# A change to a kernel

A Trainium2 kernel in raw Bass. Each change is traced through the code before it is run; then its result is given, and at the end why.

## The kernel

This version passes the check below. Parts that the changes do not touch are left out, as marked.

~~~python
from contextlib import ExitStack
import concourse.bass as bass
from concourse import mybir
F32 = mybir.dt.float32
F32R = mybir.dt.float32r
ACT = mybir.ActivationFunctionType
ALU = mybir.AluOpType
AX_X = mybir.AxisListType.X
P = 128
SEQS, LEN = 2, 1024
TOKENS = SEQS * LEN
CH = 512
CHUNKS = TOKENS // CH
HALVES = LEN // CH
HEADS, HD = 16, 64
PAIRS = HEADS // 2
STEPS = SEQS * PAIRS
KT = LEN // P
TT = CH // P
EXPERTS = 16
EPAIRS = EXPERTS // 2
# ... lines 22 to 24 left out
MOE_W = {"wg": EPAIRS * P, "wu": EPAIRS * P, "wd": EPAIRS * P, "wc": HALO * P}
# ... lines 26 to 30 left out
SCALE = HD ** -0.5
CW = 128
LO = 32
W_QK = 2 * P
W_V = W_QK + P
# ... lines 36 to 38 left out
    def sb(self, name, shape, dt=F32):
        return self.ctx.enter_context(self.nc.sbuf_tensor(self.tag + name, shape, dt))
    def ps(self, name, shape):
        return self.ctx.enter_context(self.nc.psum_tensor(self.tag + name, shape, F32))
    def sem(self, name):
        return self.ctx.enter_context(self.nc.semaphore(self.tag + name))
class Const:
    pass
def tile(t):
    return slice(t * P, t * P + P)
def first_norm(nc, c, a, x, xn, eps, weights_t, moe_w, sel, head_w, s_in, s_in2, s_head):
    with ExitStack() as ctx:
        at = Place(nc, ctx)
# ... lines 52 to 74 left out
        norm, inverse = ([at.sb(f"{n}{i}", [P, TT]) for i in range(2)] for n in ("norm", "inv"))
# ... lines 76 to 79 left out
        s_fill, s_mean, s_cen, s_sq, s_var, s_sd, s_rs = (
            at.sem(n) for n in ("s_fill", "s_mean", "s_cen", "s_sq", "s_var", "s_sd", "s_rs"))
        s_spread, s_cur, s_logits, s_keep, s_lg, s_whi = (
            at.sem(n) for n in ("s_spread", "s_cur", "s_logits", "s_keep", "s_lg", "s_whi"))
# ... lines 84 to 92 left out
        with nc.Block() as block:
            @block.sync
            def _(sp):
                for i in range(2):
                    sp.dma_start(x[:, i, :], a["x"][:, i * CH:i * CH + CH]).then_inc(s_in, 16)
                sp.dma_start(c.ident[:, :], a["ident"]).then_inc(s_in, 16)
# ... lines 99 to 105 stand in the diff
                    sp.dma_start(t[:, :], a[n]).then_inc(s_raw, 16)
                sp.dma_start(sel_raw[:, :], a["sel"]).then_inc(s_raw, 16)
                for n, t in head_w.items():
                    sp.dma_start(t[:, :], a[n]).then_inc(s_head, 16)
            @block.gpsimd
            def _(pool):
# ... lines 112 to 132 left out
            def _(pe):
                pe.wait_ge(s_fill, 1)
                pe.wait_ge(s_in, 16 * 3)
                for first in (0, 2):
# ... lines 137 to 143 stand in the diff
                    for i in both:
                        pe.wait_ge(s_sq, i + 1)
                        for t in range(TT):
# ... lines 147 to 248 left out
def head_attention(nc, c, a, xn, w, s_head, mlp_w, s_mlp):
    BLK = 128
    BLOCKS = TOKENS // BLK
    GROUPS = 4
    G = 8
    PER_BLOCK = BLK // (GROUPS * G)
    TURNS = BLOCKS * PER_BLOCK
    with ExitStack() as ctx:
        at = Place(nc, ctx, "ha_")
        wq, wkv, wo = (w[n][:, :].rearrange("k (h n) -> k h n", n=P) for n in ("wq0", "wkv0", "wo0"))
# ... lines 259 to 264 left out
        total = [at.sb(f"total{i}", [P, GROUPS]) for i in range(4)]
        rtotal = [at.sb(f"rtotal{i}", [P, GROUPS]) for i in range(4)]
        ex = [at.sb(f"ex{i}", [P, GROUPS, P]) for i in range(4)]
        prob = [at.sb(f"prob{i}", [P, GROUPS, P]) for i in range(4)]
# ... lines 269 to 271 left out
        pj_ps = [at.ps(f"pj_ps{i}", [P, 4, BLK]) for i in range(2)]
        s_ps = [at.ps(f"s_ps{i}", [P, GROUPS, P]) for i in range(2)]
        v_ps, p_ps = at.ps("v_ps", [P, GROUPS, P]), at.ps("p_ps", [P, GROUPS, P])
        o_ps, y_ps = at.ps("o_ps", [P, GROUPS, G * PAIRS]), at.ps("y_ps", [P, BLK])
        s_pj, s_pjout = at.sem("s_pj"), at.sem("s_pjout")
# ... lines 277 to 293 left out
        with nc.Block() as block:
# ... lines 295 to 442 left out
            def _(pool):
                for t in range(TURNS):
                    if t >= 4:
                        pool.wait_ge(s_pturn, t - 3)
                    pool.wait_ge(s_rt, t + 1)
# ... lines 448 to 454 stand in the diff
        g_ps, u_ps, w_ps = ([at.ps(f"{n}{i}", [P, CH]) for i in range(2)] for n in ("g_ps", "u_ps", "w_ps"))
        y_ps, n_ps = at.ps("y_ps", [P, CH]), at.ps("n_ps", [P, CH])
        x_hi, x_lo = ([at.sb(f"xm_{part}{i}", [P, HALO + CH], F32R) for i in range(2)] for part in ("hi", "lo"))
        sg, su = ([at.sb(f"{n}{i}", [P, CH]) for i in range(2)] for n in ("sg", "su"))
        RING = 4
        h = [at.sb(f"h{i}", [P, CH]) for i in range(RING)]
        h_hi, h_lo = ([at.sb(f"h{i}{part}", [P, CH], F32R) for i in range(RING)] for part in ("hi", "lo"))
        own, gate, res, new = (at.sb(n, [P, CH]) for n in ("own", "gate", "res", "new"))
        centred, squares, rsquares = (at.sb(n, [P, CH]) for n in ("n1cen", "n1sq", "r1sq"))
        norm, inverse, rnorm, rclip, rinverse = (at.sb(n, [P, TT]) for n in ("n1norm", "n1inv", "r1norm", "r1clip", "r1inv"))
        s_g, s_u, s_w, s_sg, s_su, s_h, s_hhi, s_hlo, s_y = (
            at.sem(n) for n in ("s_g", "s_u", "s_w", "s_sg", "s_su", "s_h", "s_hhi", "s_hlo", "s_y"))
        s_xhi, s_xlo, s_w8, s_own, s_sum, s_gate, s_gated, s_new = (
# ... lines 468 to 480 stand in the diff
            return n // EPAIRS - 1, NORMS[slice(*NORMS_AT[n % EPAIRS])]
        def hi_lo(w, e):
            return [t[:, tile(e)] for t in moe_w[w]]
# ... lines 484 to 487 left out
        with nc.Block() as block:
            @block.tensor
            def _(pe):
                def product(to, w, e, k, cut, first, last):
                    hi, lo = hi_lo(w, e)
# ... lines 493 to 561 left out
            def _(act):
                act.activation(x_hi[0][:, :], xn[:, 0, :], ACT.Copy).then_inc(s_xhi, 1)
                for n in range(END):
# ... lines 565 to 582 left out
                    for name in names:
# ... lines 584 to 589 left out
                        elif name == "sd":
                            act.wait_ge(s_var, kn + 1)
                            act.activation(norm[:, :], n_ps[:, 0:TT], ACT.Sqrt, bias=eps[:, :]).then_inc(s_sd, 1)
                        elif name == "rsq":
                            act.wait_ge(s_xn, kn + 1)
                            act.activation(rsquares[:, :], xn[:, kn, now], ACT.Square).then_inc(s_rsq, 1)
# ... lines 596 to 601 stand in the diff
                dve.wait_ge(s_xhi, 1)
                dve.tensor_tensor(x_lo[0][:, :], xn[:, 0, :], x_hi[0][:, :].bitcast(F32), ALU.subtract).then_inc(s_xlo, 1)
                for n in range(END):
# ... lines 605 to 615 left out
                    for name in names:
# ... lines 617 to 636 left out
                        elif name == "rclip":
                            dve.wait_ge(s_rsd, kn + 1)
                            dve.tensor_scalar(rclip[:, :], rnorm[:, :], RMS_EPS, None, ALU.max).then_inc(s_rclip, 1)
                        elif name == "rrs":
                            dve.wait_ge(s_rclip, kn + 1)
                            dve.reciprocal(rinverse[:, :], rclip[:, :]).then_inc(s_rrs, 1)
                        elif name == "xr":
                            dve.wait_ge(s_gcol, 1)
# ... lines 645 to 650 stand in the diff
                        dve.wait_ge(s_w8, k + 1)
                        dve.tensor_tensor(own[:, :], xn[:, k, now], w_ps[0][:, :], ALU.mult).then_inc(s_own, 1)
            @block.gpsimd
            def _(pool):
                for n in range(END):
                    k, e = at_chunk(n)
                    t = n - 1
                    if 0 <= t < ALL:
                        r = t % RING
                        if t >= RING:
                            pool.wait_ge(s_y, t - RING + 1)
                        pool.wait_ge(s_hhi, t + 1)
                        pool.tensor_tensor(h_lo[r][:, :], h[r][:, :], h_hi[r][:, :].bitcast(F32), ALU.subtract)\
                            .then_inc(s_hlo, 1)
                    if e == 2 and k + 1 < CHUNKS:
# ... lines 666 to 980 stand in the diff
        w_hi = {n: at.sb(f"{n}_hi", list(t.shape), F32R) for n, t in raw.items()}
        w_lo = {n: at.sb(f"{n}_lo", list(t.shape), F32R) for n, t in raw.items()}
        x_hi, x_lo = (at.sb(n, [P, CH], F32R) for n in ("x_hi", "x_lo"))
        act_hi, act_lo = ([[at.sb(f"act{i}{m}{part}", [P, CH], F32R) for m in range(HT)] for i in range(3)]
                          for part in ("hi", "lo"))
        RING = 3
# ... lines 987 to 989 left out
        BANKS = 7
        bank = [at.ps(f"bank{i}", [P, CH]) for i in range(BANKS + 1)]
        s_hi_w, s_lo_w = at.sem("s_hi_w"), at.sem("s_lo_w")
        s_full = [at.sem(f"s_full{i}") for i in range(BANKS)]
        s_sg, s_t, s_a, s_hi, s_hi_a, s_lo = (at.sem(n) for n in ("s_sg", "s_t", "s_a", "s_hi", "s_hi_a", "s_lo"))
# ... lines 995 to 1000 left out
        def use(k, layer, m, second=0):
# ... lines 1002 to 1012 left out
        with nc.Block() as block:
# ... lines 1014 to 1019 left out
                def bank_free(b, n):
                    if n == 0:
                        return
                    k, layer, m, second = used((n - 1) * BANKS + b)
                    if layer:
                        pe.wait_ge(s_a, k * 2 * HT + (layer - 1) * HT + m + 1)
                    elif second:
                        pe.wait_ge(s_t, k * HT + m + 1)
                    else:
                        pe.wait_ge(s_sg, k * HT + m + 1)
# ... lines 1030 to 1098 left out
            def _(dve):
# ... lines 1100 to 1107 left out
                for k in range(CHUNKS + 1):
# ... lines 1109 to 1139 left out
                    for layer in (1, 2):
                        for m in range(HT):
# ... lines 1142 to 1148 left out
                            hi = act_hi[layer][m]
# ... lines 1150 to 1154 left out
            def _(sp):
                for k in range(CHUNKS):
                    sp.wait_ge(s_fin, k + 1)
                    sp.dma_start(out[:, k * CH:k * CH + CH], fin[:, :]).then_inc(s_store, 16)
                sp.wait_ge(s_store, 16 * CHUNKS)
def two_layers(nc, a, out):
    with ExitStack() as ctx:
# ... lines 1162 to 1168 stand in the diff
        c.cols = at.sb("cols", [P, 2 + 4 * HT + 1 + 1])
# ... lines 1170 to 1175 stand in the diff
        with ExitStack() as first_layer:
            one = Place(nc, first_layer)
            weights_t = one.sb("weights_t", [CW, CHUNKS, CH], F32R)
            moe_w = {n: [one.sb(f"{n}_{part}", [P, size], F32R) for part in ("hi", "lo")] for n, size in MOE_W.items()}
            sel = one.sb("sel", [CW, (EPAIRS + 1) * P], F32R)
            head_w = {n: one.sb("head_" + n, [P, size]) for n, size in HEAD_W.items()}
# ... lines 1182 to 1189 stand in the diff
    import concourse.bacc as bacc
    from concourse.bass_utils import run_bass_kernel_spmd
# ... lines 1192 to 1232 left out
    sel = np.zeros((CW, EPAIRS + 1, P), f)
    for e in range(EXPERTS):
        rows = [e, LO + e] if e < EXPERTS - 1 else [EXPERTS]
# ... lines 1236 to 1256 left out
~~~

## The check

Each version is built for the chip and then run in the instruction-level simulator with its race detector on. The run must end, and the outputs must be finite and agree with the reference within bounds. A version can fail by a data race, a semaphore race, a deadlock, NaN or inf, wrong values, a read of memory that it has not written, or a refusal by the build. The simulator fills memory that was never written with NaN and refuses most reads of bytes that still belong to an earlier tile.

## Change 1, to the kernel above

~~~diff
--- before.py
+++ after.py
@@ -99,7 +99,6 @@
                 for i in range(2, CHUNKS):
                     sp.dma_start(x[:, i, :], a["x"][:, i * CH:i * CH + CH]).then_inc(s_in2, 16)
                 sp.dma_start(c.cols[:, :], a["cols"]).then_inc(s_in2, 16)
-                sp.dma_start(c.diag[:, :], a["diag"]).then_inc(s_in2, 16)
                 sp.dma_start(rw[:, :], a["rw"]).then_inc(s_l, 16)
                 sp.dma_start(rb[:, :, :], a["rb"].rearrange("p (t n) -> p t n", t=TT)).then_inc(s_l, 16)
                 for n, t in raw.items():
@@ -137,7 +136,7 @@
                     both = (first, first + 1)
                     for i in both:
                         if i == 2:
-                            pe.wait_ge(s_in2, 16 * 4)
+                            pe.wait_ge(s_in2, 16 * 3)
                         if i >= 2:
                             pe.wait_ge(s_cur, i - 1)
                         pe.matmul(n_ps[i % 2][:, :], c.mean[:, :], x[:, i, :], start=True, stop=True).then_inc(s_mean, 1)
@@ -448,7 +447,7 @@
                     pool.tensor_tensor(prob[t % 4][:, :, :], ex[t % 4][:, :, :],
                                        rtotal[t % 4][:, :].unsqueeze(2).to_broadcast([P, GROUPS, P]), ALU.mult)\
                         .then_inc(s_norm, 1)
-def moe_ffn(nc, c, x, xn, xr, eps, weights_t, moe_w, sel):
+def moe_ffn(nc, c, x, xn, xr, xr_hi, xr_lo, eps, weights_t, moe_w, sel):
     with ExitStack() as ctx:
         at = Place(nc, ctx)
         gcol = at.sb("gcol", [P, 1])
@@ -468,13 +467,13 @@
             at.sem(n) for n in ("s_xhi", "s_xlo", "s_w8", "s_own", "s_sum", "s_gate", "s_gated", "s_new"))
         s_mean, s_cen, s_sq, s_var, s_sd, s_rs, s_spread, s_xn = (
             at.sem(n) for n in ("s_mean", "s_cen", "s_sq", "s_var", "s_sd", "s_rs", "s_spread", "s_xn"))
-        s_rsq, s_rvar, s_rsd, s_rclip, s_rrs, s_rspread, s_xr = (
-            at.sem(n) for n in ("s_rsq", "s_rvar", "s_rsd", "s_rclip", "s_rrs", "s_rspread", "s_xr"))
+        s_rsq, s_rvar, s_rsd, s_rclip, s_rrs, s_rspread, s_xr, s_xrhi, s_xrlo = (
+            at.sem(n) for n in ("s_rsq", "s_rvar", "s_rsd", "s_rclip", "s_rrs", "s_rspread", "s_xr", "s_xrhi", "s_xrlo"))
         s_gcol = at.sem("s_gcol")
         ALL = CHUNKS * EPAIRS
         NORMS = ("sum", "gate", "gated", "new", "mean", "cen", "sq", "var", "sd", "rs", "spread", "xn",
-                 "rsq", "rvar", "rsd", "rclip", "rrs", "rspread", "xr")
-        NORMS_AT = ((), (0, 2), (2, 4), (4, 7), (7, 10), (10, 13), (13, 16), (16, 19))
+                 "rsq", "rvar", "rsd", "rclip", "rrs", "rspread", "xr", "xr_hi", "xr_lo")
+        NORMS_AT = ((), (0, 2), (2, 4), (4, 7), (7, 10), (10, 13), (13, 16), (16, 21))
         def norms(n):
             if n < EPAIRS or n % EPAIRS == 0:
                 return 0, ()
@@ -596,6 +595,9 @@
                         elif name == "rsd":
                             act.wait_ge(s_rvar, kn + 1)
                             act.activation(rnorm[:, :], n_ps[:, 0:TT], ACT.Sqrt).then_inc(s_rsd, 1)
+                        elif name == "xr_hi":
+                            act.wait_ge(s_xr, kn + 1)
+                            act.activation(xr_hi[:, kn, :], xr[:, kn, :], ACT.Copy).then_inc(s_xrhi, 1)
             @block.vector
             def _(dve):
                 dve.tensor_scalar(gcol[:, :], c.cols[:, 1:2], 1.0, float(P) ** 0.5, ALU.add, ALU.mult).then_inc(s_gcol, 1)
@@ -645,6 +647,10 @@
                             dve.wait_ge(s_rspread, kn + 1)
                             dve.scalar_tensor_tensor(out=xr[:, kn, :], in0=xn[:, kn, now], scalar=gcol[:, :], in1=n_ps[:, :],
                                                      op0=ALU.mult, op1=ALU.mult).then_inc(s_xr, 1)
+                        elif name == "xr_lo":
+                            dve.wait_ge(s_xrhi, kn + 1)
+                            dve.tensor_tensor(xr_lo[:, kn, :], xr[:, kn, :], xr_hi[:, kn, :].bitcast(F32), ALU.subtract)\
+                               .then_inc(s_xrlo, 1)
                     if n < ALL and e == EPAIRS - 1:
                         if k:
                             dve.wait_ge(s_sum, k)
@@ -666,315 +672,334 @@
                         pool.wait_ge(s_xhi, k + 2)
                         pool.tensor_tensor(x_lo[(k + 1) % 2][:, :], xn[:, k + 1, :], x_hi[(k + 1) % 2][:, :].bitcast(F32),
                                            ALU.subtract).then_inc(s_xlo, 1)
-def attention(nc, c, a, xr):
+def attention(nc, c, a, xr, xr_hi, xr_lo):
     with ExitStack() as ctx:
         at = Place(nc, ctx)
-        w_cur = at.sb("w_cur", [P, 2, W_V])
-        wo_cur = at.sb("wo_cur", [P, 2, P])
-        q_a, k_a, q_b, k_b = (at.sb(n, [P, 2, 2, LEN], F32R) for n in ("q_a", "k_a", "q_b", "k_b"))
-        own_rows = [slice(0, HD), slice(HD, P)]
-        other_rows = [slice(HD, P), slice(0, HD)]
+        w_raw = at.sb("w_raw", [P, PAIRS, W_V])
+        w_hi, w_lo = (at.sb(n, [P, PAIRS, W_QK], F32R) for n in ("w_hi", "w_lo"))
+        wo = at.sb("wo", [P, PAIRS, P])
+        diag = at.sb("diag_all", [P, LEN])
+        q_hi, q_lo, k_hi, k_lo = (at.sb(n, [P, 2, LEN], F32R) for n in ("q_hi", "q_lo", "k_hi", "k_lo"))
+        q_max = at.sb("q_max", [P, LEN], F32R)
+        minus = at.sb("minus", [P, P], F32R)
         v_cur = at.sb("v_cur", [P, 2, KT, P])
-        RING = 8
-        prob = at.sb("prob", [P, RING, CH])
+        RING = 6
+        prob = at.sb("prob", [P, RING, 2, CH])
         acc = at.sb("acc", [P, HALVES, 2, CH])
         mx_part = at.sb("mx_part", [P, 2, KT, 2])
-        mx_row = at.sb("mx_row", [P, 2, KT])
-        rden = at.sb("rden", [P, HALVES, CH])
-        o_n = at.sb("o_n", [P, HALVES, CH])
-        st_ps, mx_ps, o_ps, pj_ps = (at.ps(n, [P, 2, CH]) for n in ("st_ps", "mx_ps", "o_ps", "pj_ps"))
-        s_qfill, s_kfill = at.sem("s_qfill"), at.sem("s_kfill")
-        s_w, s_wo = ([at.sem(f"{n}{i}") for i in range(2)] for n in ("s_w", "s_wo"))
-        s_pj = [at.sem(f"s_pj{i}") for i in range(2)]
-        s_st, s_exp, s_mx, s_mxr = (at.sem(n) for n in ("s_st", "s_exp", "s_mx", "s_mxr"))
-        s_pv, s_acc = at.sem("s_pv"), at.sem("s_acc")
-        s_hi, s_lo, s_v, s_row = (at.sem(n) for n in ("s_hi", "s_lo", "s_v", "s_row"))
-        s_den, s_rcp, s_on, s_out = (at.sem(n) for n in ("s_den", "s_rcp", "s_on", "s_out"))
+        mx_row = at.sb("mx_row", [P, 2, HD])
+        o_sum, rden, o_n = (at.sb(n, [P, HALVES, CH]) for n in ("o_sum", "rden", "o_n"))
+        st_ps = at.ps("st_ps", [P, 2, 2, CH])
+        mx_ps = at.ps("mx_ps", [P, 2, CH])
+        o_ps, pj_ps = at.ps("o_ps", [P, CH]), at.ps("pj_ps", [P, CH])
+        s_fill, s_rowfill, s_w, s_wo, s_whi, s_wlo = (
+            at.sem(n) for n in ("s_fill", "s_rowfill", "s_w", "s_wo", "s_whi", "s_wlo"))
+        s_pj = at.sem("s_pj")
+        s_st, s_exp, s_acc, s_pv = (at.sem(n) for n in ("s_st", "s_exp", "s_acc", "s_pv"))
+        s_mx, s_mxr, s_row, s_max = (at.sem(n) for n in ("s_mx", "s_mxr", "s_row", "s_max"))
+        s_hi, s_lo, s_v, s_den, s_osum, s_rcp, s_on, s_out = (
+            at.sem(n) for n in ("s_hi", "s_lo", "s_v", "s_den", "s_osum", "s_rcp", "s_on", "s_out"))
+        BATCHES = 8
+        ADDS = 14
+        RCPS = 4
         QK = (("qk", 0, 0), ("qk", 1, 0), ("qk", 1, 1), ("qk", 0, 1))
-        RCPS = 4
-        ADDS = 28
-        slots = [[] for _ in range(48)]
-        for place, u in zip((0, 4, 7, 11), QK):
-            slots[place].append(u)
-        for half, place in ((0, 27), (1, 3)):
-            slots[place].append(("den", half))
-            for n in range(RCPS):
-                slots[place + 1 + 2 * n].append(("rcp", half, n))
-            slots[place + 9].append(("norm", half))
-            slots[place + 12].append(("out", half))
-        for half, place in enumerate((17, 19)):
-            slots[place].append(("v", half))
-        for n, place in enumerate([i for i in range(9, 48) if i not in (30, 34, 35)][:32]):
-            slots[place].append(("mx", n))
-        for h, place in enumerate((36, 46)):
-            slots[place].append(("tr", h))
-        mx_tiles = [(h, i, 0) for h in range(2) for i in range(TT)]
-        mx_tiles += [(h, i, 1) for h in range(2) for i in range(TT)]
-        mx_tiles += [(h, i, keys) for h in range(2) for i in range(TT, KT) for keys in range(2)]
-        def stands(u, m):
-            if u[0] in ("qk", "v", "tr", "mx"):
-                return -1 <= m < STEPS - 1
-            return 0 <= m - u[1] < STEPS
-        turns = [(u, m) for m in range(-1, STEPS + 1) for slot in slots for u in slot
-                 if u[0] in ("qk", "v", "tr", "den", "out") and stands(u, m)]
+        BEFORE = (QK[0], QK[1], QK[2], ("tr", 1), ("out", 1), QK[3], ("v", 0), ("tr", 0))
+        AFTER = {1: ("den", 1), 2: ("out", 0), 5: ("den", 0), 6: ("v", 1)}
+        AHEAD = {**{u: 1 for u in QK}, ("v", 0): 1, ("v", 1): 1, ("tr", 0): 1, ("tr", 1): 0, ("den", 0): 0,
+                 ("den", 1): -1, ("out", 0): -1, ("out", 1): -1}
+        MX = [(i, keys) for first in (0, TT) for keys in range(2) for i in range(first, first + TT)]
+        def before(m, b):
+            q = m + AHEAD[BEFORE[b]]
+            return (q, BEFORE[b]) if 0 <= q < STEPS else None
+        def after(m, b):
+            if b not in AFTER:
+                return None
+            q = m + AHEAD[AFTER[b]]
+            return (q, AFTER[b]) if 0 <= q < STEPS else None
+        turns = [u for m in range(-1, STEPS + 1) for b in range(BATCHES) for u in (before(m, b), after(m, b)) if u]
         turn_of = {turn: n for n, turn in enumerate(turns)}
-        def bank(u, m):
-            n = turn_of[u, m]
-            return n % 2, n // 2
-        def here(slot, m):
-            return [u for u in slots[slot] if stands(u, m)]
+        def maximum(m, b, second):
+            n = 2 * (BATCHES * (m + 1) + b - 3) + second
+            return (n // 16, n % 16) if 0 <= n < 16 * STEPS else None
         def half_of(half):
             return slice(half * CH, half * CH + CH)
+        def rows(h):
+            return slice(HD * h, HD * h + HD)
+        def chunk(q, half):
+            return q // PAIRS * HALVES + half
         with nc.Block() as block:
             @block.sync
             def _(sp):
-                def load(p):
-                    if p >= 2:
-                        i, n = bank(("v", 1), p - 3)
-                        sp.wait_ge(s_pj[i], n + 1)
-                    sp.dma_start(w_cur[:, p % 2, :], a["w1"][p % PAIRS, :, :]).then_inc(s_w[p % 2], 16)
-                    if p >= 2:
-                        i, n = bank(("out", 1), p - 1)
-                        sp.wait_ge(s_pj[i], n + 1)
-                    sp.dma_start(wo_cur[:, p % 2, :], a["wo1"][p % PAIRS, :, :]).then_inc(s_wo[p % 2], 16)
-                for p in range(STEPS):
-                    load(p)
+                for p in range(PAIRS):
+                    sp.dma_start(w_raw[:, p, :], a["w1"][p, :, :]).then_inc(s_w, 16)
+                sp.dma_start(diag[0:KT, :], a["diag"]).then_inc(s_wo, 16)
+                sp.dma_start(diag[HD:HD + KT, :], a["diag"]).then_inc(s_wo, 16)
+                for p in range(PAIRS):
+                    sp.dma_start(wo[:, p, :], a["wo1"][p, :, :]).then_inc(s_wo, 16)
             @block.tensor
             def _(pe):
-                def pv(m, s):
-                    half, j = s // KT, s % KT
-                    pe.wait_ge(s_exp, 32 * m + 2 * s + 2)
-                    if j == 0 and m >= 1:
-                        pe.wait_ge(s_on, 2 * (m - 1) + half + 1)
-                    for h in range(2):
-                        mm = pe.matmul(o_ps[64 * h:64 * h + 64, half, :], v_cur[:, m % 2, j, HD * h:HD * h + HD],
-                                       prob[:, (2 * s + h) % RING, :], start=(j == 0), stop=(j == KT - 1),
-                                       skip_group_check=True)
-                    mm.then_inc(s_pv, 1)
-                def bank_free(u, m):
-                    n = turn_of[u, m] - 2
-                    if n < 0:
+                def bank_free(turn):
+                    if turn == 0:
                         return
-                    old, m_old = turns[n]
-                    if old[0] == "qk":
-                        pe.wait_ge(s_lo, 10 * (m_old + 1) + 2 * QK.index(old) + 2)
-                    elif old[0] == "tr":
-                        pe.wait_ge(s_lo, 10 * (m_old + 1) + 9 + old[1])
-                    elif old[0] == "v":
-                        pe.wait_ge(s_v, 2 * (m_old + 1) + old[1] + 1)
-                    elif old[0] == "den":
-                        pe.wait_ge(s_den, 2 * (m_old - old[1]) + old[1] + 1)
+                    q, u = turns[turn - 1]
+                    if u[0] == "qk":
+                        pe.wait_ge(s_lo, 4 * q + QK.index(u) + 1)
+                    elif u[0] == "tr":
+                        pe.wait_ge(s_max, 2 * q + u[1] + 1)
+                    elif u[0] == "v":
+                        pe.wait_ge(s_v, 2 * q + u[1] + 1)
+                    elif u[0] == "den":
+                        pe.wait_ge(s_den, 2 * q + u[1] + 1)
                     else:
-                        pe.wait_ge(s_out, 2 * (m_old - old[1]) + old[1] + 1)
-                def unit(u, m):
-                    nxt = (m + 1) % 2
-                    i, n = bank(u, m)
-                    bank_free(u, m)
-                    out = pj_ps[:, i, :]
+                        pe.wait_ge(s_out, 2 * q + u[1] + 1)
+                def unit(q, u):
+                    bank_free(turn_of[q, u])
+                    p = q % PAIRS
                     if u[0] == "qk":
                         _, t, half = u
-                        if u == QK[0]:
-                            pe.wait_ge(s_w[nxt], 16 * ((m + 1) // 2 + 1))
-                        mm = pe.matmul(out, w_cur[:, nxt, tile(t)], xr[:, (m + 1) // PAIRS * HALVES + half, :],
-                                       start=True, stop=True)
+                        if u == QK[0] and q < PAIRS:
+                            pe.wait_ge(s_wlo, q + 1)
+                        hi, lo = xr_hi[:, chunk(q, half), :], xr_lo[:, chunk(q, half), :]
+                        pe.matmul(pj_ps[:, :], w_hi[:, p, tile(t)], hi, start=True, stop=False)
+                        pe.matmul(pj_ps[:, :], w_hi[:, p, tile(t)], lo, start=False, stop=False)
+                        mm = pe.matmul(pj_ps[:, :], w_lo[:, p, tile(t)], hi, start=False, stop=True)
                     elif u[0] == "v":
-                        for i_v in range(TT):
-                            mm = pe.matmul(out[:, tile(i_v)], xr[:, (m + 1) // PAIRS * HALVES + u[1], tile(i_v)],
-                                           w_cur[:, nxt, W_QK:W_V], start=True, stop=True)
+                        for i in range(TT):
+                            mm = pe.matmul(pj_ps[:, tile(i)], xr[:, chunk(q, u[1]), tile(i)], w_raw[:, p, W_QK:W_V],
+                                           start=True, stop=True)
                     elif u[0] == "tr":
-                        pe.wait_ge(s_row, 2 * (m + 1) + u[1] + 1)
-                        mm = pe.transpose(out[0:KT, 0:P], mx_row[:, u[1], :], c.ident[:, :])
+                        pe.wait_ge(s_row, 2 * q + u[1] + 1)
+                        mm = pe.transpose(pj_ps[:, 0:P], mx_row[:, :, :].rearrange("p h i -> p (h i)"), c.ident[:, :])
                     elif u[0] == "den":
-                        q, half = m - u[1], u[1]
-                        pe.wait_ge(s_acc, ADDS * q + 14 * (half + 1))
+                        half = u[1]
+                        pe.wait_ge(s_acc, ADDS * q + 7 * (half + 1))
                         for h in range(2):
-                            mm = pe.matmul(out[64 * h:64 * h + 64, :], c.ones[:, 0:64], acc[:, half, h, :],
+                            mm = pe.matmul(pj_ps[rows(h), :], c.ones[:, 0:HD], acc[:, half, h, :],
                                            start=True, stop=True, skip_group_check=True)
                     else:
-                        q, half = m - u[1], u[1]
-                        pe.wait_ge(s_wo[q % 2], 16 * (q // 2 + 1))
+                        half = u[1]
+                        if q == 0 and half == 0:
+                            pe.wait_ge(s_wo, 16 * (2 + PAIRS))
                         pe.wait_ge(s_on, 2 * q + half + 1)
-                        mm = pe.matmul(out, wo_cur[:, q % 2, :], o_n[:, half, :], start=True, stop=True)
-                    mm.then_inc(s_pj[i], 1)
-                def maxima(n, m):
-                    h, i, keys = mx_tiles[n]
-                    nxt = (m + 1) % 2
-                    if n in (0, 8, 16):
-                        pe.wait_ge(s_lo, 10 * (m + 1) + {0: 4, 8: 6, 16: 8}[n])
-                    if n >= 2 or m >= 0:
-                        pe.wait_ge(s_mxr, 32 * (m + 1) + n - 1)
-                    pe.matmul(mx_ps[:, n % 2, :], q_a[:, nxt, h, tile(i)], k_a[:, nxt, h, half_of(keys)],
-                              start=True, stop=True).then_inc(s_mx, 1)
-                def beside(slot, m):
-                    for u in here(slot, m):
-                        if u[0] == "mx":
-                            maxima(u[1], m)
-                        elif u[0] not in ("rcp", "norm"):
-                            unit(u, m)
+                        mm = pe.matmul(pj_ps[:, :], wo[:, p, :], o_n[:, half, :], start=True, stop=True)
+                    mm.then_inc(s_pj, 1)
+                def maxima(q, n):
+                    i, keys = MX[n]
+                    if n in (0, 4, 8):
+                        pe.wait_ge(s_lo, 4 * q + {0: 2, 4: 3, 8: 4}[n])
+                    if n or q:
+                        pe.wait_ge(s_mxr, 16 * q + n)
+                    for h in range(2):
+                        mm = pe.matmul(mx_ps[:, h, :], q_hi[rows(h), q % 2, tile(i)], k_hi[rows(h), q % 2, half_of(keys)],
+                                       start=True, stop=True)
+                    mm.then_inc(s_mx, 1)
+                def scores(m, s):
+                    half, j = s // KT, s % KT
+                    if j == 0:
+                        pe.wait_ge(s_max, 2 * m + half + 1)
+                    if m or s >= 2:
+                        pe.wait_ge(s_exp, 16 * m + s - 1)
+                    st = st_ps[:, s % 2, :, :]
+                    for h in range(2):
+                        pe.matmul(st[:, h, :], k_hi[rows(h), m % 2, tile(j)], q_hi[rows(h), m % 2, half_of(half)],
+                                  start=True, stop=False)
+                    for h in range(2):
+                        pe.matmul(st[:, h, :], k_hi[rows(h), m % 2, tile(j)], q_lo[rows(h), m % 2, half_of(half)],
+                                  start=False, stop=False)
+                    for h in range(2):
+                        pe.matmul(st[:, h, :], k_lo[rows(h), m % 2, tile(j)], q_hi[rows(h), m % 2, half_of(half)],
+                                  start=False, stop=False)
+                    for h in range(2):
+                        mm = pe.matmul(st[:, h, :], minus[rows(h), :], q_max[rows(h), half_of(half)],
+                                       start=False, stop=True)
+                    mm.then_inc(s_st, 1)
+                def outputs(m, s):
+                    half, j = s // KT, s % KT
+                    if s == 0:
+                        pe.wait_ge(s_v, 2 * m + 2)
+                    if j == 0 and (m or half):
+                        pe.wait_ge(s_osum, 2 * m + half)
+                    pe.wait_ge(s_exp, 16 * m + s + 1)
+                    for h in range(2):
+                        mm = pe.matmul(o_ps[rows(h), :], v_cur[:, m % 2, j, rows(h)], prob[:, (16 * m + s) % RING, h, :],
+                                       start=(j == 0), stop=(j == KT - 1), skip_group_check=True)
+                    mm.then_inc(s_pv, 1)
                 for m in range(-1, STEPS + 1):
-                    own = 0 <= m < STEPS
-                    for s in range(16):
-                        half, j = s // KT, s % KT
-                        if own and s == 0:
-                            if m == 0:
-                                pe.wait_ge(s_kfill, 3)
-                            pe.wait_ge(s_v, 2 * m + 2)
-                        for h in range(2):
-                            if own:
-                                if s == 0:
-                                    pe.wait_ge(s_lo, 10 * m + 9 + h)
-                                if m or s or h:
-                                    pe.wait_ge(s_exp, 32 * m + 2 * s + h - 1)
-                                pe.matmul(st_ps[:, h, :], k_a[:, m % 2, h, tile(j)], q_a[:, m % 2, h, half_of(half)],
-                                          start=True, stop=False)
-                                pe.matmul(st_ps[:, h, :], k_b[:, m % 2, h, tile(j)], q_b[:, m % 2, h, half_of(half)],
-                                          start=False, stop=True).then_inc(s_st, 1)
-                            beside(3 * s + h, m)
-                        if s == 0 and m >= 1:
-                            pv(m - 1, 15)
-                        if s and own:
-                            pv(m, s - 1)
-                        beside(3 * s + 2, m)
+                    for b in range(BATCHES):
+                        first, second = maximum(m, b, 0), maximum(m, b, 1)
+                        if first:
+                            maxima(*first)
+                        if 0 <= m < STEPS:
+                            if m == 0 and b == 0:
+                                pe.wait_ge(s_fill, 1)
+                            scores(m, 2 * b)
+                            scores(m, 2 * b + 1)
+                        if second:
+                            maxima(*second)
+                        if before(m, b):
+                            unit(*before(m, b))
+                        last = 16 * m + 2 * b - 2
+                        if 0 <= last < 16 * STEPS:
+                            outputs(last // 16, last % 16)
+                            outputs(last // 16, last % 16 + 1)
+                        if after(m, b):
+                            unit(*after(m, b))
             @block.scalar
             def _(act):
+                def split(p):
+                    act.wait_ge(s_w, 16 * PAIRS)
+                    act.activation(w_hi[:, p, :], w_raw[:, p, 0:W_QK], ACT.Copy).then_inc(s_whi, 1)
+                def unit(q, u):
+                    if u[0] == "qk":
+                        _, t, half = u
+                        if u == QK[0] and q >= 2:
+                            act.wait_ge(s_st, 16 * (q - 1))
+                        act.wait_ge(s_pj, turn_of[q, u] + 1)
+                        act.activation((k_hi if t else q_hi)[:, q % 2, half_of(half)], pj_ps[:, :], ACT.Copy)\
+                           .then_inc(s_hi, 1)
+                    elif u[0] == "v":
+                        if u[1] == 0 and q >= 2:
+                            act.wait_ge(s_pv, 16 * (q - 1))
+                        act.wait_ge(s_pj, turn_of[q, u] + 1)
+                        act.activation(v_cur[:, q % 2, TT * u[1]:TT * u[1] + TT, :],
+                                       pj_ps[:, :].rearrange("p (t n) -> p t n", t=TT), ACT.Copy).then_inc(s_v, 1)
+                    elif u[0] == "den":
+                        half = u[1]
+                        if q:
+                            act.wait_ge(s_on, 2 * (q - 1) + half + 1)
+                        act.wait_ge(s_pj, turn_of[q, u] + 1)
+                        act.activation(rden[:, half, :], pj_ps[:, :], ACT.Copy).then_inc(s_den, 1)
+                def keep(q, half):
+                    if q:
+                        act.wait_ge(s_on, 2 * (q - 1) + half + 1)
+                    act.wait_ge(s_pv, 16 * q + KT * (half + 1))
+                    act.activation(o_sum[:, half, :], o_ps[:, :], ACT.Copy).then_inc(s_osum, 1)
+                split(0)
                 for m in range(-1, STEPS + 1):
-                    nxt = (m + 1) % 2
-                    for slot in range(48):
-                        s, h = slot // 3, slot % 3
-                        if 0 <= m < STEPS and h < 2:
-                            act.wait_ge(s_st, 32 * m + 2 * s + h + 1)
-                            if m or s >= 4:
-                                act.wait_ge(s_pv, 16 * m + s - 3)
-                                p = 16 * m + s - 4
-                                act.wait_ge(s_acc, ADDS * (p // 16) + 14 * (p % 16 // KT) + 2 * max(1, p % KT))
-                            act.activation(prob[:, (2 * s + h) % RING, :], st_ps[:, h, :], ACT.Exp, scale=SCALE)\
-                               .then_inc(s_exp, 1)
-                        for u in here(slot, m):
-                            if u[0] == "qk":
-                                _, t, half = u
-                                i, n = bank(u, m)
-                                if u == QK[0] and m >= 1:
-                                    act.wait_ge(s_st, 32 * m)
-                                act.wait_ge(s_pj[i], n + 1)
-                                cut = half_of(half)
-                                to = q_a if t == 0 else k_a
-                                for head in range(2):
-                                    rows = own_rows[head]
-                                    second = q_b[rows, nxt, head, cut] if t == 0 else k_a[other_rows[head], nxt, head, cut]
-                                    act.activation(to[rows, nxt, head, cut], pj_ps[rows, i, :], ACT.Copy)
-                                    act.activation(second, pj_ps[rows, i, :], ACT.Copy).then_inc(s_hi, 1)
-                            elif u[0] == "den":
-                                q, half = m - u[1], u[1]
-                                i, n = bank(u, m)
-                                if q:
-                                    act.wait_ge(s_on, 2 * (q - 1) + half + 1)
-                                act.wait_ge(s_pj[i], n + 1)
-                                act.activation(rden[:, half, :], pj_ps[:, i, :], ACT.Copy).then_inc(s_den, 1)
-                            elif u[0] == "v":
-                                i, n = bank(u, m)
-                                if u[1] == 0 and m >= 1:
-                                    act.wait_ge(s_pv, 16 * m)
-                                act.wait_ge(s_pj[i], n + 1)
-                                act.activation(v_cur[:, nxt, TT * u[1]:TT * u[1] + TT, :],
-                                               pj_ps[:, i, :].rearrange("p (t n) -> p t n", t=TT), ACT.Copy)\
-                                   .then_inc(s_v, 1)
+                    for b in range(BATCHES):
+                        if 0 <= m < STEPS:
+                            for s in (2 * b, 2 * b + 1):
+                                n = 16 * m + s
+                                act.wait_ge(s_st, n + 1)
+                                if n >= RING:
+                                    old = n - RING
+                                    act.wait_ge(s_pv, old + 1)
+                                    act.wait_ge(s_acc, ADDS * (old // 16) + 7 * (old % 16 // KT) + max(1, old % KT))
+                                act.activation(prob[:, n % RING, :, :], st_ps[:, s % 2, :, :], ACT.Exp, scale=SCALE)\
+                                   .then_inc(s_exp, 1)
+                        if before(m, b):
+                            unit(*before(m, b))
+                        if m == -1 and b < PAIRS - 1:
+                            split(b + 1)
+                        if b == 4 and 0 <= m < STEPS:
+                            keep(m, 0)
+                        if b == 0 and m >= 1:
+                            keep(m - 1, 1)
+                        if after(m, b):
+                            unit(*after(m, b))
             @block.vector
             def _(dve):
-                dve.memset(c.y[:, :], 0.0)
-                for h in range(2):
-                    d = dve.memset(q_b[other_rows[h], :, h, :].bitcast(F32), 0.0)
-                d.then_inc(s_qfill, 1)
+                def split(p):
+                    dve.wait_ge(s_whi, p + 1)
+                    dve.tensor_tensor(w_lo[:, p, :], w_raw[:, p, 0:W_QK], w_hi[:, p, :].bitcast(F32), ALU.subtract)\
+                       .then_inc(s_wlo, 1)
+                def low(q, u):
+                    _, t, half = u
+                    dve.wait_ge(s_hi, 4 * q + QK.index(u) + 1)
+                    hi, lo = (k_hi, k_lo) if t else (q_hi, q_lo)
+                    dve.tensor_tensor(lo[:, q % 2, half_of(half)], pj_ps[:, :], hi[:, q % 2, half_of(half)].bitcast(F32),
+                                      ALU.subtract).then_inc(s_lo, 1)
+                def spread_max(q, u):
+                    half = u[1]
+                    dve.wait_ge(s_pj, turn_of[q, u] + 1)
+                    dve.tensor_tensor(q_max[:, half_of(half)].rearrange("p (i n) -> p i n", i=TT),
+                                      pj_ps[:, 0:P].unsqueeze(1).to_broadcast([P, TT, P]),
+                                      diag[:, half_of(half)].rearrange("p (i n) -> p i n", i=TT), ALU.mult)\
+                       .then_inc(s_max, 1)
+                def add_out(q, u):
+                    half = u[1]
+                    if q % PAIRS:
+                        dve.wait_ge(s_out, 2 * (q - 1) + half + 1)
+                    dve.wait_ge(s_pj, turn_of[q, u] + 1)
+                    y = c.y[:, q // PAIRS * LEN + half * CH:q // PAIRS * LEN + half * CH + CH]
+                    if q % PAIRS:
+                        dve.tensor_tensor(y, pj_ps[:, :], y, ALU.add).then_inc(s_out, 1)
+                    else:
+                        dve.tensor_copy(y, pj_ps[:, :]).then_inc(s_out, 1)
+                def maxima(q, n):
+                    i, keys = MX[n]
+                    dve.wait_ge(s_mx, 16 * q + n + 1)
+                    dve.reduce_max(mx_part[:, :, i, keys:keys + 1], mx_ps[:, :, :], AX_X).then_inc(s_mxr, 1)
+                    if n in (7, 15):
+                        first = 0 if n == 7 else TT
+                        dve.wait_ge(s_mxr, 16 * q + n + 1)
+                        dve.reduce_max(mx_row[:, :, first:first + TT], mx_part[:, :, first:first + TT, :], AX_X)\
+                           .then_inc(s_row, 1)
+                def invert(q, half, first):
+                    if first == 0:
+                        dve.wait_ge(s_den, 2 * q + half + 1)
+                    for n in (first, first + 1):
+                        part = rden[:, half, tile(n)]
+                        dve.reciprocal(part, part).then_inc(s_rcp, 1)
+                def normalize(q, half):
+                    if q:
+                        dve.wait_ge(s_pj, turn_of[q - 1, ("out", half)] + 1)
+                    dve.wait_ge(s_osum, 2 * q + half + 1)
+                    dve.wait_ge(s_rcp, RCPS * (2 * q + half + 1))
+                    dve.tensor_tensor(o_n[:, half, :], o_sum[:, half, :], rden[:, half, :], ALU.mult).then_inc(s_on, 1)
+                dve.memset(mx_row[:, :, :], 0.0).then_inc(s_rowfill, 1)
+                dve.memset(mx_part[:, :, :, :], 0.0).then_inc(s_rowfill, 1)
+                split(0)
                 for m in range(-1, STEPS + 1):
-                    nxt = (m + 1) % 2
-                    for slot in range(48):
-                        for u in here(slot, m):
-                            if u[0] == "qk":
-                                _, t, half = u
-                                i, n = bank(u, m)
-                                cut = half_of(half)
-                                for h in range(2):
-                                    rows = own_rows[h]
-                                    dve.wait_ge(s_hi, 8 * (m + 1) + 2 * QK.index(u) + h + 1)
-                                    hi = (q_a if t == 0 else k_a)[rows, nxt, h, cut]
-                                    to = q_a[other_rows[h], nxt, h, cut] if t == 0 else k_b[rows, nxt, h, cut]
-                                    dve.tensor_tensor(to, pj_ps[rows, i, :], hi.bitcast(F32), ALU.subtract)\
-                                       .then_inc(s_lo, 1)
-                            elif u[0] == "tr":
-                                h = u[1]
-                                i, n = bank(u, m)
-                                if m == -1 and h == 0:
-                                    dve.wait_ge(s_qfill, 1)
-                                dve.wait_ge(s_pj[i], n + 1)
-                                first = other_rows[h].start
-                                dve.tensor_tensor(
-                                    q_b[first:first + KT, nxt, h, :].rearrange("p (i n) -> p i n", i=KT),
-                                    pj_ps[0:KT, i, 0:P].unsqueeze(1).to_broadcast([KT, KT, P]),
-                                    c.diag[:, :].rearrange("p (i n) -> p i n", i=KT), ALU.mult).then_inc(s_lo, 1)
-                            elif u[0] == "rcp":
-                                _, half, n = u
-                                q = m - half
-                                dve.wait_ge(s_den, 2 * q + half + 1)
-                                part = rden[:, half, tile(n)]
-                                dve.reciprocal(part, part).then_inc(s_rcp, 1)
-                            elif u[0] == "norm":
-                                half = u[1]
-                                q = m - half
-                                if q:
-                                    i, n = bank(("out", half), m - 1)
-                                    dve.wait_ge(s_pj[i], n + 1)
-                                dve.wait_ge(s_pv, 16 * q + KT * (half + 1))
-                                dve.wait_ge(s_rcp, RCPS * (2 * q + half + 1))
-                                dve.tensor_tensor(o_n[:, half, :], o_ps[:, half, :], rden[:, half, :], ALU.mult)\
-                                   .then_inc(s_on, 1)
-                            elif u[0] == "out":
-                                half = u[1]
-                                q = m - half
-                                i, n = bank(u, m)
-                                if q:
-                                    dve.wait_ge(s_out, 2 * (q - 1) + half + 1)
-                                dve.wait_ge(s_pj[i], n + 1)
-                                y = c.y[:, q // PAIRS * LEN + half * CH:q // PAIRS * LEN + half * CH + CH]
-                                dve.tensor_tensor(y, pj_ps[:, i, :], y, ALU.add).then_inc(s_out, 1)
-                            elif u[0] == "mx":
-                                n = u[1]
-                                h, i, keys = mx_tiles[n]
-                                if (i, keys) == (0, 0) and m >= 0:
-                                    dve.wait_ge(s_row, 2 * m + h + 1)
-                                dve.wait_ge(s_mx, 32 * (m + 1) + n + 1)
-                                dve.reduce_max(mx_part[:, h, i, keys:keys + 1], mx_ps[:, n % 2, :], AX_X)\
-                                   .then_inc(s_mxr, 1)
-                                if (i, keys) == (KT - 1, 1):
-                                    if m >= 0:
-                                        i_tr, n_tr = bank(("tr", h), m - 1)
-                                        dve.wait_ge(s_pj[i_tr], n_tr + 1)
-                                    dve.wait_ge(s_mxr, 32 * (m + 1) + n + 1)
-                                    dve.reduce_max(mx_row[:, h, :], mx_part[:, h, :, :], AX_X).then_inc(s_row, 1)
+                    for b in range(BATCHES):
+                        first, second = maximum(m, b, 0), maximum(m, b, 1)
+                        if first:
+                            if first == (0, 0):
+                                dve.wait_ge(s_rowfill, 2)
+                            maxima(*first)
+                        last_b = b - 1
+                        if last_b >= 0 and after(m, last_b) and AFTER[last_b][0] == "out":
+                            add_out(*after(m, last_b))
+                        at_b = before(m, b)
+                        if at_b and at_b[1][0] == "tr":
+                            if at_b == (0, ("tr", 0)):
+                                dve.wait_ge(s_fill, 2)
+                                dve.wait_ge(s_wo, 16 * (2 + PAIRS))
+                            spread_max(*at_b)
+                        if second:
+                            maxima(*second)
+                        if at_b and at_b[1][0] == "qk":
+                            low(*at_b)
+                        if at_b and at_b[1][0] == "out":
+                            add_out(*at_b)
+                        if m == -1 and b < PAIRS - 1:
+                            split(b + 1)
+                        if b in (6, 7) and 0 <= m < STEPS:
+                            invert(m, 0, 2 * (b - 6))
+                        if b in (2, 3) and m >= 1:
+                            invert(m - 1, 1, 2 * (b - 2))
+                        if b == 7 and 0 <= m < STEPS:
+                            normalize(m, 0)
+                        if b == 3 and m >= 1:
+                            normalize(m - 1, 1)
             @block.gpsimd
             def _(pool):
-                for h in range(2):
-                    pool.memset(k_b[other_rows[h], :, h, :].bitcast(F32), 0.0).then_inc(s_kfill, 1)
-                pool.wait_ge(s_kfill, 2)
-                for h in range(2):
-                    first = other_rows[h].start
-                    d = pool.memset(k_b[first:first + KT, :, h, :].bitcast(F32), -1.0)
-                d.then_inc(s_kfill, 1)
+                pool.memset(minus[:, :].bitcast(F32), -1.0).then_inc(s_fill, 1)
                 for m in range(STEPS):
                     for s in range(16):
                         half, j = s // KT, s % KT
                         if j == 0:
                             continue
-                        for h in range(2):
-                            new, total = prob[:, (2 * s + h) % RING, :], acc[:, half, h, :]
-                            if j == 1:
-                                first = prob[:, (2 * s + h - 2) % RING, :]
-                                if m:
-                                    i, n = bank(("den", half), m - 1 + half)
-                                    pool.wait_ge(s_pj[i], n + 1)
-                            else:
-                                first = total
-                                pool.wait_ge(s_acc, ADDS * m + 14 * half + 2 * (j - 1) + h - 1)
-                            pool.wait_ge(s_exp, 32 * m + 2 * s + h + 1)
-                            pool.tensor_tensor(total, first, new, ALU.add).then_inc(s_acc, 1)
+                        new, total = prob[:, (16 * m + s) % RING, :, :], acc[:, half, :, :]
+                        if j == 1:
+                            old = prob[:, (16 * m + s - 1) % RING, :, :]
+                            if m:
+                                pool.wait_ge(s_pj, turn_of[m - 1, ("den", half)] + 1)
+                        else:
+                            old = total
+                            pool.wait_ge(s_acc, ADDS * m + 7 * half + j - 1)
+                        pool.wait_ge(s_exp, 16 * m + s + 1)
+                        pool.tensor_tensor(total, old, new, ALU.add).then_inc(s_acc, 1)
 def mlp_ffn(nc, c, x, xn, out, raw, s_mlp):
     with ExitStack() as ctx:
         at = Place(nc, ctx)
@@ -1162,7 +1187,6 @@
         at = Place(nc, ctx)
         c = Const()
         c.ident = at.sb("ident", [P, P])
-        c.diag = at.sb("diag", [KT, LEN])
         c.ones = at.sb("ones", [P, P])
         c.mean = at.sb("mean", [P, P])
         c.y = at.sb("y", [P, TOKENS])
@@ -1170,6 +1194,7 @@
         x = at.sb("x", [P, CHUNKS, CH])
         xn = at.sb("xn", [P, CHUNKS, HALO + CH])
         xr = at.sb("xr", [P, CHUNKS, CH])
+        xr_hi, xr_lo = (at.sb(n, [P, CHUNKS, CH], F32R) for n in ("xr_hi", "xr_lo"))
         eps = at.sb("eps", [P, 1])
         mlp_w = {n: at.sb(f"{n}_w", [P, of, size]) for n, (of, size) in MLP_W.items()}
         s_in, s_in2, s_mlp = at.sem("s_in"), at.sem("s_in2"), at.sem("s_mlp")
@@ -1182,8 +1207,8 @@
             s_head = one.sem("s_head")
             first_norm(nc, c, a, x, xn, eps, weights_t, moe_w, sel, head_w, s_in, s_in2, s_head)
             head_attention(nc, c, a, xn, head_w, s_head, mlp_w, s_mlp)
-            moe_ffn(nc, c, x, xn, xr, eps, weights_t, moe_w, sel)
-        attention(nc, c, a, xr)
+            moe_ffn(nc, c, x, xn, xr, xr_hi, xr_lo, eps, weights_t, moe_w, sel)
+        attention(nc, c, a, xr, xr_hi, xr_lo)
         mlp_ffn(nc, c, x, xn, out, mlp_w, s_mlp)
 def kernel(**inputs):
     import numpy as np
~~~

### Trace

1. Hunks in order.
 - first_norm: the `diag` DMA on `s_in2` goes, and the PE wait falls from 16*4 to 16*3.
 - moe_ffn: new arguments `xr_hi`, `xr_lo`, new semaphores `s_xrhi`, `s_xrlo`, two new NORMS names, last window (16, 21), and one new instruction each on scalar and vector.
 - attention: rewritten. It has new SBUF tensors (`w_raw`, `w_hi/lo`, `wo`, `diag`, `q_hi`..`k_lo`, `q_max`, `minus`, `o_sum`), a `prob` ring of 6, PSUM tensors st/mx/o/pj, a new schedule in 8 batches, and all semaphores renamed.
 - two_layers: `c.diag` goes, `xr_hi` and `xr_lo` of [P, 4, 512] come, and the calls change.

2. `s_in2` in first_norm. The increments are i=2, i=3 and cols, so 3 × 16 = 48. The wait is `pe.wait_ge(s_in2, 16 * 3)`, which matches the full total. Other waits on it, if any, are in lines left out.

3. moe_ffn. NORMS had 19 names; with two more, indices 19 and 20 are xr_hi and xr_lo, and slice(16, 21) covers rrs, rspread, xr, xr_hi, xr_lo. Could the two engines block each other? Vector issues xr (inc `s_xr`), then waits `s_xrhi` for xr_lo. Scalar waits `s_xr` kn+1 and writes xr_hi with `.then_inc(s_xrhi, 1)`. That is a chain with no cycle. Both operands are SBUF, and the F32R input is read through bitcast. Each kn has its own slice, so nothing is overwritten.

4. PSUM space in attention. st_ps holds 2*2*512*4 = 8192 bytes, 4 banks; mx_ps 2 banks; o_ps 1; pj_ps 1. The total is 8, which fits exactly. SBUF in attention: 12288 + 16384 + 4096 + 4096 + 32768 + 4096 + 512 + 8192 + 24576 + 8192 + 128 + 512 + 12288 = 128128 bytes. The persistent ones add about 50.7 KB plus `mlp_w`, whose sizes are left out, so no total can be formed. Against about 208 KiB usable some 34 KB stay for mlp_w.

5. Schedule at m=-1. `before` with AHEAD 1 gives q=0 at b=0 (qk 0,0), b=1 (qk 1,0), b=2 (qk 1,1), b=5 (qk 0,1), b=6 (v 0) and b=7 (tr 0). b=3 is tr 1 with q=-1, absent; b=4 is out 1 with q=-2, absent. `after` gives b=6 (v 1), q=0. Turns are therefore 0..3 qk, 4 v0, 5 v1, 6 tr0.

6. Weights. sp loads 8 pieces with `s_w` = 128. Scalar waits `16 * PAIRS` = 128, the full total. split(0) gives `s_whi` 1, vector gives `s_wlo` 1, and PE waits `s_wlo, q + 1` = 1 for q=0. This progresses.

7. qk units with one pj bank. Turn 1 waits `s_lo` 1. Scalar copies hi after `s_pj` 1, and vector waits `s_hi` 1 and subtracts with inc `s_lo`. PE, scalar and vector touch the bank in turn, so there is no collision here. Turn 4 waits `s_lo` 4, which turn 3 gives. Turn 5 waits `s_v` 1, turn 6 waits `s_v` 2; scalar gives both.

8. Maxima at m=-1. n = 2*(b-3)+second, so b=3 gives n=0,1, b=6 gives 6,7 and b=7 gives 8,9. n=0 needs `s_lo` 2, n=4 (b=5) needs 3 and n=8 (b=7) needs 4; all come from earlier batches. Heads use different row tiles but write different banks, `mx_ps[:, h, :]`, so the row-tile bank rule is kept. On vector, (0, 0) waits `s_rowfill` 2, and two memsets increment it. n=7 then writes mx_row with `s_row` 1, so PE's tr 0 passes `s_row` 1 and gives `s_pj` 7.

9. Vector at m=-1, b=7. It handles maxima n=8 (PE gave it after `s_mxr` 8), then at_b = (0, ("tr", 0)). The code runs `dve.wait_ge(s_fill, 2)` and `dve.wait_ge(s_wo, 16 * (2 + PAIRS))`. The second: 2 diag DMAs plus 8 wo DMAs = 160, matched. Who brings `s_fill` to 2? In attention the increments are: sync none, tensor none, scalar none, vector only `s_rowfill`, and pool `pool.memset(minus[:, :].bitcast(F32), -1.0).then_inc(s_fill, 1)`. Pool does this once, outside any loop. The total is 1. All five engine programs of attention stand fully in the diff, so no hidden increment exists there. The `s_fill` of first_norm is another semaphore, taken from its own context.

10. Consequence. Vector stays at that wait, spread_max never runs and `s_max` stays 0. PE at m=0, b=0 passes maxima n=10 once `s_mxr` is 10, but n=9 is on vector after the stuck wait, so `s_mxr` stops at 9 and PE stops in `maxima(0, 10)`. Even past it, scores(0, 0) needs `s_max` 1. Scalar waits `s_st` 1 for ever, and pool waits `s_exp`. No engine can release vector.

11. diag itself. Rows 0..7 and 64..71 are loaded by DMA, while spread_max reads `diag[:, half_of(half)]` over all 128 partitions. Rows 8..63 and 72..127 have no writer, so this would be a read of unwritten memory (kind G). The missing second increment fits a missing fill of this tensor. This read is behind the unmet wait on the same in-order vector queue, so it is never reached.

12. Remaining places. c.y is no longer zeroed, but q % PAIRS == 0 uses `dve.tensor_copy`, a first write. Pool's adds touch SBUF only. The ring waits in scalar cover `s_pv` and `s_acc`. `o_ps` is released through `s_osum`: for m=0, half 1 it waits 1, after keep(0, 0) at b=4. None of this is met before the stop.

13. Weighing. The wait for 2 on a semaphore whose only increment is 1 holds on every schedule and comes before the read of unwritten diag rows. Before it, no race or illegal operand was found in the printed lines; only the unformed SBUF total stays as a small risk of a build refusal. The forecast is a deadlock in attention at the vector wait on `s_fill`.

Verdict before the run: it deadlocks (chance of passing: 2 in 100).

### Result

The version deadlocked.

~~~text
DeadlockException: Deadlock detected!
simulate(): machine quiescent with 19 timeline(s) still parked — deadlock:
  core 0 I-11135: parked on SemWait { wait: SyncWait { sync_type: semaphore, id: 183, ant_name: Some("s_st"), wait_mode: sem_ge_imm, wait_value: Some(1), wait_reg: None }, receive_overhead_ns: 8 }
  core 0 I-12593: parked on SemWait { wait: SyncWait { sync_type: semaphore, id: 176, ant_name: Some("s_fill"), wait_mode: sem_ge_imm, wait_value: Some(2), wait_reg: None }, receive_overhead_ns: 11 }
  core 0 I-13715: parked on SemWait { wait: SyncWait { sync_type: semaphore, id: 184, ant_name: Some("s_exp"), wait_mode: sem_ge_imm, wait_value: Some(2), wait_reg: None }, receive_overhead_ns: 35 }
[cut]
~~~

## Trying a fix

Steps 9 and 10 found it: the vector queue is the `s_fill` line parked at 2, scalar is `s_st` at 1, pool is `s_exp` at 2; the rest is cut. Step 11's missing zero fill of `diag` supplies the second increment, provided it precedes both `diag` loads.

~~~diff
--- before.py
+++ after.py
@@ -733,4 +733,5 @@
                 for p in range(PAIRS):
                     sp.dma_start(w_raw[:, p, :], a["w1"][p, :, :]).then_inc(s_w, 16)
+                sp.wait_ge(s_fill, 2)
                 sp.dma_start(diag[0:KT, :], a["diag"]).then_inc(s_wo, 16)
                 sp.dma_start(diag[HD:HD + KT, :], a["diag"]).then_inc(s_wo, 16)
@@ -986,4 +987,5 @@
             def _(pool):
                 pool.memset(minus[:, :].bitcast(F32), -1.0).then_inc(s_fill, 1)
+                pool.memset(diag[:, :], 0.0).then_inc(s_fill, 1)
                 for m in range(STEPS):
                     for s in range(16):
~~~

Pool's two memsets wait for nothing, so `s_fill` reaches 2, releasing sync and vector. The DMAs then overwrite only rows 0..7 and 64..71 of a zeroed `diag`, so `spread_max` reads written bytes. Tensor's wait for 1 still counts the `minus` fill, which comes first in pool's queue. No space is added. The batches after the former stop have not yet run, so a hidden second fault is the main risk. Chance of passing: 85 in 100.

The patched version passed the check.

The run confirms that the second increment releases every queue and that, with the fill, the outputs agree; it was not run on a chip. The patch cures the fault: vector keeps its wait for 2 and `spread_max` reads a fully written `diag`. The new sync wait orders more than `diag` needs only in that it holds the eight `wo` loads behind the fill; the `minus` fill that it also counts comes first in pool's queue anyway. No part of the change is given up.

## Why change 1 failed

The deciding rule comes from the code: a wait for 2 cannot be met by a total of 1. Before the change each fill total met its wait: three increments for `pe.wait_ge(s_kfill, 3)`, one for `s_qfill`; `c.diag` had only KT rows, all loaded by DMA. A chip would hang too, since the Trainium skill's page "Debugging Trainium Hangs" names unsatisfiable semaphore waits as a cause (not run).

The trace in hindsight. The forecast was right. Step 9 decided it, counting every `s_fill` increment against the wait for 2. Step 10's chain recounts correctly: n=0 to n=8 give `s_mxr` 9, while `maxima(0, 10)` needs 10.

One false step: step 1 says "all semaphores renamed". Of the 19 old names, 17 stay, among them `s_w`, `s_st`, `s_exp` and `s_lo`; only `s_qfill` and `s_kfill` go.

Step 11 named a second fault, `diag` rows 8..63 and 72..127 without a writer. The patched version does not have it, because pool fills all of `diag` before the loads. Step 4 rested on `mlp_w` sizes left out; the run shows that the build went through, which settles the space doubt.

To carry over. When a rewrite brings new semaphores or changes waits, sum the increments of each semaphore across all engine programs and compare the total with the largest wait. Where a total falls short, also check for a tensor that is only partly loaded and whose fill is missing.
